# Six-phase transformer stack of quantised FFNs, attention and top-two mixture of experts

A Trainium2 kernel in raw Bass, and a series of changes to it. Each change is traced through the code, then its result is given.

The kernel keeps 4096 tokens of width 128 in `X` in SBUF and runs six phases over it: two runs of a block-quantised FFN, two attentions and two mixture-of-experts layers, each adding its result into `X`. The five engines have separate instruction streams, ordered by named semaphores with explicit counts, and four of them meet in `ended` after each phase. A mixture phase routes tokens in groups of four tiles, scatters their normalised rows with a destination index into `slots` in DRAM, and runs 72 expert tiles through a ring of four buffers. Each expert tile is transposed, multiplied with the weights that an id in `eid` selects, and scattered into `outs`, from where the rows are gathered and added with their router weights. PSUM banks are reused behind waits that follow their last reads.

## The inputs

The reference program's inputs, by name, type and shape:

~~~text
L0_attn_x: float32 [16, 256, 128]
L0_attn_Wqa: float32 [128, 64]
L0_attn_Wqb: float32 [64, 128]
L0_attn_Wkva: float32 [128, 32]
L0_attn_Wkvb: float32 [32, 64]
L0_attn_Wout: float32 [128, 128]
L0_attn_bout: float32 [128]
L0_ffn_w_gate: float32 [352, 128]
L0_ffn_w_up: float32 [352, 128]
L0_ffn_w_down: float32 [128, 352]
L1_attn_Wqkv: float32 [128, 384]
L1_attn_bqkv: float32 [384]
L1_attn_Wout: float32 [128, 128]
L1_attn_bout: float32 [128]
L1_ffn_router_w: float32 [8, 128]
L1_ffn_w_gate: float32 [8, 128, 512]
L1_ffn_w_up: float32 [8, 128, 512]
L1_ffn_w_down: float32 [8, 512, 128]
~~~

## The kernel

This version passes the check below. Parts that the changes do not touch are left out, as marked.

~~~python
from contextlib import ExitStack
import numpy as np
import concourse.bass as bass
from concourse import mybir
F32 = mybir.dt.float32
BF16 = mybir.dt.bfloat16
I32 = mybir.dt.int32
ALU = mybir.AluOpType
ACT = mybir.ActivationFunctionType
AX = mybir.AxisListType
P = 128
D = 128
B, S = 16, 256
NT = B * S // P
EPS = 1e-5
I0 = 352
BLK = 16
NBX, NBH = D // BLK, I0 // BLK
HC = [(0, 128), (128, 128), (256, 96)]
EXPO, HALF = 0x7F800000, 0x00400000
MAGIC = 1.5 * 2.0 ** 22
NUDGE = 1.0 - 2.0 ** -22
H, DH = 16, 8
SL = 64
QL, KVL = 64, 32
NEG = -1e30
NE, FF = 8, 512
FC = FF // P
GT = 4
NG = NT // GT
DR = D + 1
RING = 4
NS = 72
assert NS % RING == 0 and NS >= (2 * NT * P + NE * (P - 1)) // P
CR = 2
ROUND = 1.5 * 2.0 ** 23
def ds(start, n):
    return slice(start, start + n) if isinstance(start, int) else bass.ds(start, n)
class Chain:
    def __init__(self, eng, sem):
        self.eng, self.sem, self.base, self.n = eng, sem, 0, 0
# ... lines 42 to 44 left out
    def settle(self):
        self.wait_ge(self.sem, self.base + self.n)
    def wait_ge(self, sem, value):
        self.eng.wait_ge(sem, value)
# ... lines 49 to 54 left out
    def leave(self, passes):
        assert self.n == self.per_pass, (self.n, self.per_pass)
        self.base, self.n = self.start + passes * self.per_pass, 0
def quantise(nc, ch, src, t, cols, free=None, read=None):
    c = slice(*cols)
    b = slice(cols[0] // BLK, cols[1] // BLK)
# ... lines 61 to 80 left out
QD = 6
def dequantise(nc, out, t, cols, minus, done):
# ... lines 83 to 85 left out
    q = t["mg"][:, c]
    nc.gpsimd.tensor_tensor(q, t["xn"][:, c], t["mg"][:, c], ALU.subtract).then_inc(minus[0], 1)
    nc.gpsimd.wait_ge(*minus)
    nc.gpsimd.tensor_tensor(out[:, c].rearrange("p (n k) -> p n k", k=BLK), q.rearrange("p (n k) -> p n k", k=BLK),
                            t["scale"][:, b].unsqueeze(2).broadcast_to([P, nb, BLK]), ALU.mult).then_inc(done, 1)
class Stats:
    def __init__(self, k):
        self.k = k
        self.var = k.sem("variances_ready")
        self.std = k.sem("square_roots_ready")
        self.ready = k.sem("statistics_ready")
    def vector(self, eng, ch, phase):
        k, v = self.k, self.k.nc.vector
        me, ve, mo, vo = (k.bn[:, :, c] for c in (1, 2, 4, 5))
        ch.did(v.tensor_tensor(k.mean[:, :], me, mo, ALU.add))
        ch.did(v.tensor_tensor(k.nt[:, :], me, mo, ALU.subtract))
        ch.run(v.tensor_tensor(k.veps[:, :], ve, vo, ALU.add))
        ch.did(v.tensor_scalar(k.mean[:, :], k.mean[:, :], 0.5, None, ALU.mult))
        ch.did(v.tensor_scalar(k.veps[:, :], k.veps[:, :], 1.0 / D, EPS, ALU.mult, ALU.add))
        ch.run(v.tensor_tensor(k.nt[:, :], k.nt[:, :], k.nt[:, :], ALU.mult))
        v.scalar_tensor_tensor(k.veps[:, :], k.nt[:, :], 0.25, k.veps[:, :], ALU.mult, ALU.add).then_inc(self.var, 1)
        eng.wait_ge(self.std, phase + 1)
        ch.run(v.reciprocal(k.rstd[:, :], k.std[:, :]))
        ch.run(v.tensor_tensor(k.nt[:, :], k.rstd[:, :], k.rstd[:, :], ALU.mult))
        ch.run(v.tensor_tensor(k.nt[:, :], k.nt[:, :], k.veps[:, :], ALU.mult))
        ch.run(v.tensor_scalar(k.nt[:, :], k.nt[:, :], -0.5, 1.5, ALU.mult, ALU.add))
        ch.run(v.tensor_tensor(k.rstd[:, :], k.rstd[:, :], k.nt[:, :], ALU.mult))
        v.scalar_tensor_tensor(k.nmr[:, :], k.mean[:, :], -1.0, k.rstd[:, :], ALU.mult, ALU.mult).then_inc(self.ready, 1)
    def scalar(self, eng, phase):
        k = self.k
        eng.wait_ge(self.var, phase + 1)
        k.nc.scalar.activation(k.std[:, :], k.veps[:, :], ACT.Sqrt).then_inc(self.std, 1)
def bn_stats(k, tile):
    return k.nc.vector.bn_stats(k.bn[:, ds(tile, 1), :], k.X[:, ds(tile, 1), :])
def normalise(k, tile, out):
    return k.nc.vector.tensor_scalar(out, k.X[:, ds(tile, 1), :], k.mean[:, ds(tile, 1)],
                                     k.rstd[:, ds(tile, 1)], ALU.subtract, ALU.mult)
class Ffn:
    N = NT // 2
    XC, HC_, ALL = (0, 2 * D), (2 * D, 2 * D + 2 * I0), (0, 2 * D + 2 * I0)
    def __init__(self, k, run):
        self.k, self.run = k, run
        self.x0 = run * self.N
        self.q0 = run * (self.N + 2)
        self.s_xn = k.sem("ffn_xn")
        self.s_xn_read = k.sem("ffn_xn_read")
        self.s_rounded = k.sem("ffn_rounded")
        self.s_minus = k.sem("ffn_minus")
        self.s_scaled = k.sem("ffn_scaled")
        self.s_xqT_ps = k.sem("ffn_xqT_ps")
        self.s_xqT = k.sem("ffn_xqT")
        self.s_gu_ps = k.sem("ffn_gu_ps")
        self.s_silu = k.sem("ffn_silu")
        self.s_h = k.sem("ffn_h")
        self.s_hqT_ps = k.sem("ffn_hqT_ps")
        self.s_hqT = k.sem("ffn_hqT")
        self.s_y_ps = k.sem("ffn_y_ps")
        self.s_added = k.sem("ffn_added")
    def rounds(self, eng, fn, ch=None, per=0):
        n = self.N
        fn(0, True, False, False)
# ... lines 147 to 157 left out
    def cols(self, x, h):
        return self.ALL if x and h else self.XC if x else self.HC_
    def vector(self, eng, ch):
        k, v = self.k, self.k.nc.vector
        x0, q0 = self.x0, self.q0
        def fn(z, x, h, back):
            if h:
                eng.wait_ge(self.s_silu, x0 + z - 1)
                v.tensor_tensor(k.xh[:, 2 * D:].rearrange("p (a b) -> p a b", a=2), k.sg[:, :, :],
                                k.PS[:, 2:4, 0:I0], ALU.mult).then_inc(self.s_h, 1)
                eng.wait_ge(self.s_h, x0 + z - 1)
            if x:
                eng.wait_ge(self.s_xn, x0 + z + 1)
            free = (self.s_scaled, q0 + z) if not isinstance(z, int) or z or self.run else None
            quantise(k.nc, ch, k.xh, k.qt, self.cols(x, h), free,
                     (self.s_xn_read, x0 + z + 1) if x else None).then_inc(self.s_rounded, 1)
            if back:
                self.add(eng, z - 3)
        self.rounds(eng, fn, ch, QD)
        self.add(eng, self.N - 1)
    def add(self, eng, i):
        k, v = self.k, self.k.nc.vector
        eng.wait_ge(self.s_y_ps, self.x0 + i + 1)
        v.scalar_tensor_tensor(k.X[:, ds(2 * i, 2), :], k.PS[:, 7, 0:256].rearrange("p (a b) -> p a b", a=2),
                               0.5, k.X[:, ds(2 * i, 2), :], ALU.mult, ALU.add).then_inc(self.s_added, 1)
        eng.wait_ge(self.s_added, self.x0 + i + 1)
        for j in range(2):
            bn_stats(k, 2 * i + j)
    def gpsimd(self, eng, ch):
        k = self.k
        x0, q0 = self.x0, self.q0
        def fn(z, x, h, back):
            eng.wait_ge(self.s_rounded, q0 + z + 1)
            if x and (not isinstance(z, int) or z or self.run):
                eng.wait_ge(self.s_xqT_ps, x0 + z)
            if back or (h and self.run):
                eng.wait_ge(self.s_hqT_ps, x0 + z - 2)
            dequantise(k.nc, k.xhq, k.qt, self.cols(x, h), (self.s_minus, q0 + z + 1), self.s_scaled)
        self.rounds(eng, fn)
    def tensor(self, eng):
        k, t = self.k, self.k.nc.tensor
        x0, q0 = self.x0, self.q0
        def fn(z, x, h, back):
# ... lines 201 to 211 left out
            if x:
                eng.wait_ge(self.s_xqT, x0 + z + 1)
                if not isinstance(z, int) or z or self.run:
                    eng.wait_ge(self.s_h, x0 + z)
                for j in range(2):
                    for w, bank in ((0, 0), (1, 2)):
# ... lines 218 to 220 left out
            if h:
                eng.wait_ge(self.s_hqT, x0 + z - 1)
                if back:
                    eng.wait_ge(self.s_added, x0 + z - 2)
                for j in range(2):
                    for c, (o, w) in enumerate(HC):
                        last = t.matmul(k.PS[:, 7, j * D:(j + 1) * D], k.hqT[0:w, j, c, :], k.wdT[0:w, c, :],
                                        start=c == 0, stop=c == 2)
                last.then_inc(self.s_y_ps, 1)
        self.rounds(eng, fn)
    def scalar(self, eng):
        k, s = self.k, self.k.nc.scalar
        x0, n = self.x0, self.N
        def normalised(i):
            for j in range(2):
                ins = s.activation(k.xh[:, j * D:(j + 1) * D], k.X[:, ds(2 * i + j, 1), :].squeeze(1), ACT.Identity,
                                   bias=k.nmr[:, ds(2 * i + j, 1)], scale=k.rstd[:, ds(2 * i + j, 1)])
            ins.then_inc(self.s_xn, 1)
        eng.wait_ge(self.k.sem("statistics_ready"), self.phase + 1)
        normalised(0)
        def fn(z, x, h, back):
            if x:
                if not (isinstance(z, int) and z == n - 1):
                    eng.wait_ge(self.s_xn_read, x0 + z + 1)
                    normalised(z + 1)
                eng.wait_ge(self.s_xqT_ps, x0 + z + 1)
                if not isinstance(z, int) or z or self.run:
                    eng.wait_ge(self.s_gu_ps, x0 + z)
                s.activation(k.xqT[:, :], k.PS[:, 4, 0:256], ACT.Copy).then_inc(self.s_xqT, 1)
            if h:
                eng.wait_ge(self.s_hqT_ps, x0 + z - 1)
                if back:
                    eng.wait_ge(self.s_y_ps, x0 + z - 2)
                s.activation(k.hqT[:, :, 0:2, :].rearrange("p a b c -> p a (b c)"), k.PS[:, 5:7, 0:256], ACT.Copy)
                s.activation(k.hqT[0:96, :, 2, :], k.PS[0:96, 5:7, 256:384], ACT.Copy).then_inc(self.s_hqT, 1)
            if x:
                eng.wait_ge(self.s_gu_ps, x0 + z + 1)
                if not isinstance(z, int) or z or self.run:
                    eng.wait_ge(self.s_h, x0 + z)
                s.activation(k.sg[:, :, :], k.PS[:, 0:2, 0:I0], ACT.Silu).then_inc(self.s_silu, 1)
        self.rounds(eng, fn)
class Attention:
    def __init__(self, k, name, low_rank):
        self.k, self.low = k, low_rank
        self.G = 4 if low_rank else H
        self.copies = 2 if low_rank else 1
        self.KP = self.G * self.copies * SL // P
        self.NK0 = P if low_rank else S
        self.scale = DH ** -0.5 if low_rank else float(np.float32(1.0 / np.sqrt(D)))
        self.s_xn = k.sem(name + "_xn")
        self.s_xnT_ps = k.sem(name + "_xnT_ps")
        self.s_xnT = k.sem(name + "_xnT")
        self.s_low_ps = k.sem(name + "_low_ps")
        self.s_low = k.sem(name + "_low")
        self.s_proj_ps = k.sem(name + "_proj_ps")
        self.s_r = k.sem(name + "_r")
        self.s_v = k.sem(name + "_v")
        self.s_split_q = k.sem(name + "_split_q")
        self.s_split_k = k.sem(name + "_split_k")
        self.s_stT_ps = k.sem(name + "_stT_ps")
        self.s_stT = k.sem(name + "_stT")
        self.s_nat_ps = k.sem(name + "_nat_ps")
        self.s_nat_read = k.sem(name + "_nat_read")
        self.s_m = k.sem(name + "_m")
        self.s_s_ps = k.sem(name + "_s_ps")
        self.s_p = k.sem(name + "_p")
        self.s_pv = k.sem(name + "_pv")
        self.s_heads = k.sem(name + "_heads")
        self.s_back_ps = k.sem(name + "_back_ps")
        self.s_o = k.sem(name + "_o")
        self.s_oT_ps = k.sem(name + "_oT_ps")
        self.s_oT = k.sem(name + "_oT")
        self.s_y_ps = k.sem(name + "_y_ps")
        self.s_added = k.sem(name + "_added")
        self.s_rope = k.sem(name + "_rope")
        self.s_zero = k.sem(name + "_zero")
        self.s_pool = k.sem(name + "_pool")
        self.before, self.bank = None, 4
    ORDER = [(1, "split"), (2, "s", 0), (2, "s", 1), (2, "s", 2), (2, "pv", 0), (2, "s", 3), (2, "s", 4), (2, "pv", 1),
# ... lines 300 to 303 left out
    BUFFERED = ("s", "nat", "stk", "back")
# ... lines 305 to 348 left out
    def tensor(self, eng):
        k, t = self.k, self.k.nc.tensor
        G, KP = self.G, self.KP
        eng.wait_ge(self.s_zero, 3)
        eng.wait_ge(self.s_pool, 1)
        def fn(name, a, b, p):
# ... lines 355 to 449 left out
            elif name == "y":
                eng.wait_ge(self.s_oT, b + 1)
                wo, bo = (k.wout0, k.bout0) if self.low else (k.wout1, k.bout1)
                for j in range(2):
                    y = k.PS[:, 2, 256 + j * D:256 + (j + 1) * D]
                    t.matmul(y, k.oT[:, j * P:(j + 1) * P], wo[:, :], start=True, stop=False)
                    last = t.matmul(y, k.ones[0:1, :], bo[0:1, :], start=False, stop=True)
                last.then_inc(self.s_y_ps, 1)
        self.walk(eng, fn)
    def scalar(self, eng):
        k, s = self.k, self.k.nc.scalar
        KP = self.KP
        eng.wait_ge(self.s_zero, 3)
        def fn(name, a, b, p):
            if name == "xT":
                eng.wait_ge(self.s_xnT_ps, b + 1)
                if self.later(b):
                    eng.wait_ge(self.s_proj_ps, b)
                s.activation(k.xnT[:, :], k.PS[:, 0, 0:S], ACT.Copy).then_inc(self.s_xnT, 1)
            elif name == "low" and self.low:
                eng.wait_ge(self.s_low_ps, b + 1)
                s.activation(k.low[:, :], k.PS[0:QL + KVL, 1, 0:S], ACT.Copy).then_inc(self.s_low, 1)
            elif name == "proj":
                G = self.G
# ... lines 474 to 477 left out
                n = (H + G) * DH
                s.activation(k.r0[:, :, 0:n], k.PS[:, 0:2, 0:n], ACT.Copy).then_inc(self.s_r, 1)
                if self.later(b, 2):
                    eng.wait_ge(self.s_pv, 4 * (b - 1))
# ... lines 482 to 504 left out
            elif name == "evac":
# ... lines 506 to 508 left out
                s.activation(k.heads[:, 2 * a:2 * a + 2, :], k.PS[:, 2 + a, :].rearrange("p (g t) -> p g t", g=2),
                             ACT.Copy).then_inc(self.s_heads, 1)
            elif name == "oT":
                eng.wait_ge(self.s_oT_ps, b + 1)
                s.activation(k.oT[:, :], k.PS[:, 2, 0:S], ACT.Copy).then_inc(self.s_oT, 1)
        self.walk(eng, fn)
    def vector(self, eng, ch):
        k, v = self.k, self.k.nc.vector
        low = self.low
        v.memset(k.qs[:, :, :].bitcast(F32), 0.0).then_inc(self.s_zero, 1)
        v.memset(k.vt[:, :, :, :], 0.0).then_inc(self.s_zero, 1)
        eng.wait_ge(self.s_zero, 2)
        v.memset(k.vt[:, :, :, DH:DH + 1], 1.0).then_inc(self.s_zero, 1)
        qs = k.qs[:, :, :].rearrange("p a (h s d) -> p (a h) s d", s=8, d=DH)
        def fn(name, a, b, p):
            if name == "xT":
                if self.later(b):
                    eng.wait_ge(self.s_xnT_ps, b)
                for j in range(2):
                    last = normalise(k, 2 * b + j, k.xn[:, j, :])
                last.then_inc(self.s_xn, 1)
            elif name == "split":
                eng.wait_ge(self.s_r, b + 1)
# ... lines 532 to 585 left out
            elif name == "add":
                eng.wait_ge(self.s_y_ps, b + 1)
                v.tensor_tensor(k.X[:, ds(2 * b, 2), :], k.X[:, ds(2 * b, 2), :],
                                k.PS[:, 2, 256:512].rearrange("p (a c) -> p a c", a=2), ALU.add).then_inc(self.s_added, 1)
                eng.wait_ge(self.s_added, b + 1)
                for j in range(2):
                    bn_stats(k, 2 * b + j)
        per = (4 if low else 0) + 6 + 1 + 1
        self.walk(eng, fn, ch, per)
    def gpsimd(self, eng, ch):
        k, g = self.k, self.k.nc.gpsimd
        G, C = self.G, self.copies
# ... lines 598 to 635 left out
                ch.did(g.tensor_tensor(dk[:, j], dk[:, j], slot(j, 1)[:, :, 0, :], ALU.subtract))
            ch.settle()
            ch.did(copy(slot(0, 2), dk[:, 0].unsqueeze(2).broadcast_to([P, G, C, DH])))
            ch.settle()
            copy(slot(1, 2), dk[:, 1].unsqueeze(2).broadcast_to([P, G, C, DH])).then_inc(self.s_split_k, 1)
        self.walk(eng, fn, ch, 15)
class Moe:
    def __init__(self, k, name, run):
        self.k, self.run = k, run
        self.s_xn = k.sem(name + "_xn")
        self.s_xnT_ps = k.sem(name + "_xnT_ps")
        self.s_xnT = k.sem(name + "_xnT")
        self.s_lg_ps = k.sem(name + "_lg_ps")
        self.s_lg = k.sem(name + "_lg")
        self.s_top = k.sem(name + "_top")
        self.s_e = k.sem(name + "_e")
        self.s_mask = k.sem(name + "_mask")
        self.s_rank_ps = k.sem(name + "_rank_ps")
        self.s_eid = k.sem(name + "_eid")
        self.s_row = k.sem(name + "_row")
        self.s_xT_ps = k.sem(name + "_xT_ps")
        self.s_xT = k.sem(name + "_xT")
        self.s_gate_ps = k.sem(name + "_gate_ps")
        self.s_silu = k.sem(name + "_silu")
        self.s_up_ps = k.sem(name + "_up_ps")
        self.s_h = k.sem(name + "_h")
        self.s_hT_ps = k.sem(name + "_hT_ps")
        self.s_hT = k.sem(name + "_hT")
        self.s_y_ps = k.sem(name + "_y_ps")
        self.s_y = k.sem(name + "_y")
        self.s_half = k.sem(name + "_half")
        self.s_added = k.sem(name + "_added")
        self.s_reg = k.sem(name + "_reg")
        self.sc0, self.ga0 = run * 32 * (NT // RING), run * 16 * (NG // RING)
        self.ld0, self.st0 = run * 16 * (NS // RING + 1), run * 16 * (NS // RING)
        self.s_sc = [k.sem(f"moe_scattered_{i}") for i in range(RING)]
        self.s_ld = [k.sem(f"moe_loaded_{i}") for i in range(RING)]
        self.s_st = [k.sem(f"moe_stored_{i}") for i in range(RING)]
        self.s_ga = [k.sem(f"moe_gathered_{i}") for i in range(RING)]
    def tensor(self, eng):
        k, t = self.k, self.k.nc.tensor
        with eng.Fori(0, NG) as g:
            eng.wait_ge(self.s_xn, g + 1)
            eng.wait_ge(self.s_top, g + 1)
            for j in range(GT):
                last = t.transpose(k.PS[:, 0, j * P:(j + 1) * P], k.xn4[:, j, :], k.ident[:, :])
            last.then_inc(self.s_xnT_ps, 1)
            eng.wait_ge(self.s_xnT, g + 1)
            for j in range(GT):
                last = t.matmul(k.PS[:, 1, j * NE:(j + 1) * NE], k.xnTg[:, j * P:(j + 1) * P], k.rw[:, :],
                                start=True, stop=True)
            last.then_inc(self.s_lg_ps, 1)
        eng.wait_ge(self.s_mask, 1)
        t.matmul(k.PS[:, 2, 0:NT * NE], k.before[:, :], k.chosen[:, :], start=True, stop=True)
        t.matmul(k.PS[:, 3, 0:NT * NE], k.onesb[:, :], k.chosen[:, :], start=True, stop=True).then_inc(self.s_rank_ps, 1)
        eng.sem_inc(self.s_hT_ps, CR)
        eng.sem_inc(self.s_y_ps, CR)
        eng.wait_ge(self.s_eid, 1)
        eng.wait_ge(self.s_top, NG + 1)
        def expert(n):
            return t.value_load(k.eid[0:1, ds(n, 1)], min_val=0, max_val=NE - 1)
        def xT(n, r, before, back):
            eng.wait_ge(self.s_ld[r], self.ld0 + 16 * before + 16)
            if back:
                eng.wait_ge(self.s_xT, n - 1)
            t.transpose(k.PS[:, 7 * (r % 2), 0:P], k.xs[:, r, 0:D], k.ident[:, :]).then_inc(self.s_xT_ps, 1)
        def up(n, p, w, e):
            if w == 0:
                eng.wait_ge(self.s_xT, n + 1)
                eng.wait_ge(self.s_silu, n - 1 + CR)
            else:
                eng.wait_ge(self.s_h, n - 1 + CR)
            t.matmul(k.PS[:, 1 + 2 * p + w, :], k.xTs[:, p, :], k.wgu[:, w, ds(e, 1), :].squeeze(1),
                     start=True, stop=True).then_inc((self.s_gate_ps, self.s_up_ps)[w], 1)
        xT(0, 0, 0, False)
        xT(1, 1, 0, False)
        e0 = expert(0)
        up(0, 0, 0, e0)
        up(0, 0, 1, e0)
        with eng.Fori(0, NS // RING) as m:
            for u in range(RING):
                i, p = RING * m + u, u % 2
                e1 = expert(i + 1)
                up(i + 1, 1 - p, 0, e1)
                eng.wait_ge(self.s_h, i + 1 + CR)
                eng.wait_ge(self.s_hT, i + CR)
                for c in range(FC):
                    last = t.transpose(k.PS[:, 5, c * P:(c + 1) * P], k.hs[:, p, c * P:(c + 1) * P], k.ident[:, :])
                last.then_inc(self.s_hT_ps, 1)
                up(i + 1, 1 - p, 1, e1)
                e = expert(i)
                eng.wait_ge(self.s_hT, i + 1 + CR)
                eng.wait_ge(self.s_y, i + CR)
                for c in range(FC):
                    last = t.matmul(k.PS[:, 6, 0:D], k.hTs[:, p, c * P:(c + 1) * P], k.wdn[:, ds(e, 1), c, :].squeeze(1),
                                    start=c == 0, stop=c == FC - 1)
                last.then_inc(self.s_y_ps, 1)
                xT(i + 2, (u + 2) % RING, m + (u + 2) // RING, True)
    def scalar(self, eng):
        k, s = self.k, self.k.nc.scalar
        with eng.Fori(0, NG) as g:
            eng.wait_ge(self.s_xnT_ps, g + 1)
            s.activation(k.xnTg[:, :], k.PS[:, 0, :], ACT.Copy).then_inc(self.s_xnT, 1)
        eng.wait_ge(self.s_lg, 1)
        s.activation(k.ex[:, :, :], k.lg[:, :, :], ACT.Exp).then_inc(self.s_e, 1)
        eng.sem_inc(self.s_silu, CR)
        eng.sem_inc(self.s_hT, CR)
        def xT(n, p, back):
            eng.wait_ge(self.s_xT_ps, n + 1)
            if back:
                eng.wait_ge(self.s_up_ps, n - 1)
            s.activation(k.xTs[:, p, :], k.PS[:, 7 * p, 0:P], ACT.Copy).then_inc(self.s_xT, 1)
        def silu(n, p):
            eng.wait_ge(self.s_gate_ps, n + 1)
            eng.wait_ge(self.s_h, n - 1 + CR)
            s.activation(k.sgs[:, p, :], k.PS[:, 1 + 2 * p, :], ACT.Silu).then_inc(self.s_silu, 1)
        xT(0, 0, False)
        xT(1, 1, False)
        silu(0, 0)
        with eng.Fori(0, NS // RING) as m:
            for u in range(RING):
                i, p = RING * m + u, u % 2
                silu(i + 1, 1 - p)
                eng.wait_ge(self.s_hT_ps, i + 1 + CR)
                eng.wait_ge(self.s_y_ps, i - 1 + CR)
                s.activation(k.hTs[:, p, :], k.PS[:, 5, :], ACT.Copy).then_inc(self.s_hT, 1)
                xT(i + 2, p, True)
    def vector(self, eng, ch):
        k, v = self.k, self.k.nc.vector
        for s, n in ((self.s_top, 1), (self.s_h, CR), (self.s_y, CR)):
            eng.sem_inc(s, n)
        with eng.Fori(0, NG) as g:
            for j in range(GT):
                last = normalise(k, g * GT + j, k.xn4[:, j, :])
            last.then_inc(self.s_xn, 1)
            eng.wait_ge(self.s_lg_ps, g + 1)
            v.tensor_copy(k.lg[:, ds(g * GT, GT), :],
                          k.PS[:, 1, 0:GT * NE].rearrange("p (a b) -> p a b", b=NE)).then_inc(self.s_top, 1)
        eng.wait_ge(self.s_top, NG + 1)
        self.route(eng, ch)
        def rows(m):
            for u in range(RING):
                t = RING * m + u
                if not isinstance(m, int):
                    eng.wait_ge(self.s_sc[u], self.sc0 + 32 * m)
                for r in range(2):
                    normalise(k, t, k.xr[:, u, r, 0:D])
                v.tensor_copy(k.xr[:, u, :, D].bitcast(I32), k.dest[:, :, ds(t, 1)].squeeze(2))
                v.tensor_copy(k.ix[:, u, :], k.pos[:, :, ds(t, 1)].squeeze(2)).then_inc(self.s_row, 1)
        rows(0)
        with eng.Fori(1, NT // RING) as m:
            rows(m)
        def h(n, p):
            eng.wait_ge(self.s_silu, n + 1 + CR)
            eng.wait_ge(self.s_up_ps, n + 1)
            eng.wait_ge(self.s_hT_ps, n - 1 + CR)
            v.tensor_tensor(k.hs[:, p, :], k.sgs[:, p, :], k.PS[:, 2 + 2 * p, :], ALU.mult).then_inc(self.s_h, 1)
        def tiles(m):
            for u in range(RING):
                i, p = RING * m + u, u % 2
                h(i + 1, 1 - p)
                eng.wait_ge(self.s_y_ps, i + 1 + CR)
                if not isinstance(m, int) or self.run:
                    eng.wait_ge(self.s_st[u], self.st0 + 16 * m)
                v.tensor_copy(k.ys[:, u, :], k.PS[:, 6, 0:D]).then_inc(self.s_y, 1)
        h(0, 0)
        tiles(0)
        with eng.Fori(1, NS // RING) as m:
            tiles(m)
        with eng.Fori(0, NG // RING) as m:
            for u in range(RING):
                eng.wait_ge(self.s_ga[u], self.ga0 + 16 * m + 16)
                t0 = (RING * m + u) * GT
                for r, sem in ((0, self.s_half), (1, self.s_added)):
                    for j in range(GT):
                        x = k.X[:, ds(t0 + j, 1), :].squeeze(1)
                        v.scalar_tensor_tensor(x, k.yr[:, u, j, r, :], k.wt[:, r, ds(t0 + j, 1)], x,
                                               ALU.mult, ALU.add).then_inc(sem, 1)
                    eng.wait_ge(sem, t0 + GT)
                for j in range(GT):
                    bn_stats(k, t0 + j)
    def route(self, eng, ch):
# ... lines 818 to 821 left out
        ch.run(v.tensor_reduce(k.mx[:, :], lg, AX.X, ALU.max))
        v.tensor_tensor(lg, lg, bc(k.mx[:, :]), ALU.subtract).then_inc(self.s_lg, 1)
        eng.wait_ge(self.s_e, 1)
        iota = k.iota[:, :].unsqueeze(1).broadcast_to([P, NT, NE])
        src = ex
# ... lines 827 to 836 left out
        chosen = k.chosen[:, :].rearrange("p (t e) -> p t e", e=NE)
        v.tensor_tensor(chosen, oh[:, 0, :, :], oh[:, 1, :, :], ALU.add).then_inc(self.s_mask, 1)
        ch.run(v.tensor_tensor(k.mx[:, :], k.top[:, 0, :], k.top[:, 1, :], ALU.add))
        ch.run(v.reciprocal(k.mx[:, :], k.mx[:, :]))
        ch.run(v.tensor_scalar(k.mx[:, :], k.mx[:, :], 0.5, None, ALU.mult))
        for r in range(2):
            ch.did(v.tensor_tensor(k.wt[:, r, :], k.top[:, r, :], k.mx[:, :], ALU.mult))
        eng.wait_ge(self.s_rank_ps, 1)
        a, b = k.ex, k.ex2
        tot = k.lg[:, :, :]
# ... lines 847 to 865 left out
        ch.run(v.tensor_reduce(k.eidf[0:1, :], k.cmp[0:1, :, :], AX.X, ALU.add))
        v.tensor_scalar(k.eid[0:1, :], k.eidf[0:1, :], NE - 1.0, None, ALU.min).then_inc(self.s_eid, 1)
        ch.run(v.tensor_tensor(e1, e0, nt, ALU.subtract))
        ch.run(v.tensor_scalar(e1, e1, float(P), None, ALU.mult))
# ... lines 870 to 876 left out
        ch.run(v.tensor_copy(k.pos[:, :, :], k.top[:, :, :]))
    def gpsimd(self, eng, ch):
        k, g = self.k, self.k.nc.gpsimd
        for u in range(RING):
            if self.run:
                eng.wait_ge(self.s_ld[u], self.ld0)
        for t in range(NT):
            u = t % RING
            eng.wait_ge(self.s_row, t + 1)
            for r in range(2):
                g.indirect_dma_start(k.slots, bass.IndirectOffsetOnAxis(ap=k.ix[:, u, r:r + 1], axis=0),
                                     k.xr[:, u, r, :], None).then_inc(self.s_sc[u], 16)
        for i in range(NS):
            u = i % RING
            eng.wait_ge(self.s_y, i + 1 + CR)
            g.indirect_dma_start(k.outs, bass.IndirectOffsetOnAxis(ap=k.xs[:, u, D:D + 1].bitcast(I32), axis=0),
                                 k.ys[:, u, :], None).then_inc(self.s_st[u], 16)
    def sync(self, sp):
        k = self.k
        for u in range(RING):
            sp.wait_ge(self.s_sc[u], self.sc0 + 32 * (NT // RING))
        for u in range(RING):
            sp.dma_start(k.xs[:, u, :], k.slots[u * P:(u + 1) * P, :]).then_inc(self.s_ld[u], 16)
        with sp.Fori(0, NS // RING) as m:
            for u in range(RING):
                i = RING * m + u
                sp.wait_ge(self.s_xT_ps, i + 1)
                sp.wait_ge(self.s_st[u], self.st0 + 16 * m + 16)
                sp.dma_start(k.xs[:, u, :], k.slots[ds((i + RING) * P, P), :]).then_inc(self.s_ld[u], 16)
        sp.wait_ge(self.s_h, NS + 1 + CR)
        for g in range(NG):
            u = g % RING
            if g >= RING:
                sp.wait_ge(self.s_added, (g - RING + 1) * GT)
            sp.dma_start(k.yr[:, u], k.outs[g * GT * P * 2:(g + 1) * GT * P * 2, :].rearrange(
                "(t p r) d -> p t (r d)", p=P, r=2)).then_inc(self.s_ga[u], 16)
        for u in range(RING):
            sp.wait_ge(self.s_ld[u], self.ld0 + 16 * (NS // RING) + 16)
class Core:
    def __init__(self, nc, ctx):
        self.nc, self.ctx, self.sems = nc, ctx, {}
        def sb(name, shape, dt=F32):
            return ctx.enter_context(nc.sbuf_tensor(name, shape, dt))
        self.X = sb("X", [P, NT, D])
# ... lines 921 to 949 left out
        self.kT = [sb(f"kT_{i}", [P, 8, S], BF16) for i in range(2)]
        self.vt = sb("v", [P, 4, H, 32])
        self.v = [self.vt[:, 0:2], self.vt[:, 2:4]]
        self.m, self.den = sb("m", [P, 2, H]), sb("den", [P, 2 * H])
        self.pt = sb("pt", [P, 4, 2, 512])
        self.heads = self.wraw[:, 0:1024].rearrange("p (g t) -> p g t", g=4)
        self.o, self.oT = sb("o", [P, 2, D]), sb("oT", [P, S])
        self.rw, self.wgu = sb("rw", [P, NE]), sb("wgu", [P, 2, NE, FF])
        self.wdn = sb("wdn", [P, NE, FC, D])
        self.xn4, self.xnTg = sb("xn4", [P, GT, D]), sb("xnTg", [P, GT * P])
        self.lg, self.ex, self.ex2 = (sb(n, [P, NT, NE]) for n in ("lg", "ex", "ex2"))
        self.key, self.oh = sb("key", [P, NT, NE]), sb("oh", [P, 2, NT, NE])
        self.chosen, self.before = sb("chosen", [P, NT * NE], BF16), sb("before", [P, P], BF16)
        self.onesb = sb("onesb", [P, P], BF16)
        self.mx, self.top, self.wt = sb("mx", [P, NT]), sb("top", [P, 2, NT]), sb("wt", [P, 2, NT])
        self.iota, self.tiles = sb("iota", [P, NE]), sb("tiles", [1, NS + 2])
        self.small, self.cmp = sb("small", [P, 3, NE]), sb("cmp", [1, NS + 2, NE])
        self.eidf, self.eid = sb("eidf", [1, NS + 2]), sb("eid", [1, NS + 2], I32)
        self.pos, self.ix = sb("pos", [P, 2, NT], I32), sb("ix", [P, RING, 2], I32)
        self.xr, self.dest = sb("xr", [P, RING, 2, DR]), sb("dest", [P, 2, NT], I32)
        self.xs, self.ys = sb("xs", [P, RING, DR]), sb("ys", [P, RING, D])
        self.yr = self.pt[:, :, :, :].rearrange("p u a (b r d) -> p u (a b) r d", r=2, d=D)
        self.xTs = sb("xTs", [P, 2, P])
        self.sgs, self.hs, self.hTs = (self.pt[:, i, :, :] for i in range(3))
        self.empty = sb("empty", [P, RING * DR])
        self.slots = nc.dram_tensor("slots", ((NS + RING) * P, DR), F32, kind="Internal").ap()
        self.outs = nc.dram_tensor("outs", ((2 * NT + RING) * P, D), F32, kind="Internal").ap()
        self.PS = ctx.enter_context(nc.psum_tensor("PS", [P, 8, 512], F32))
    def sem(self, name):
        if name not in self.sems:
            self.sems[name] = self.ctx.enter_context(self.nc.semaphore(name))
        return self.sems[name]
NPH = 6
def build(nc, a, out):
    with ExitStack() as ctx:
        k = Core(nc, ctx)
        s_zero, s_slots = k.sem("empty_slots_loaded"), k.sem("slots_emptied")
        s_x, s_w, s_out = k.sem("x_loaded"), k.sem("weights_loaded"), k.sem("stored")
        s_wz, s_wq, s_wTp, s_wT = k.sem("w_zeroed"), k.sem("w_quantised"), k.sem("w_transposed"), k.sem("w_copied")
        s_w2, s_wr, s_wm = k.sem("later_weights_loaded"), k.sem("w_rounded"), k.sem("w_minus")
        s_vec, s_pool, s_masks = k.sem("vector_chain"), k.sem("pool_chain"), k.sem("masks_ready")
        s_phase = k.sem("phase_ended")
        kinds = [Ffn(k, 0), Attention(k, "attn0", True), Ffn(k, 1), Moe(k, "moe0", 0),
                 Attention(k, "attn1", False), Moe(k, "moe1", 1)][:NPH]
        for i, ph in enumerate(kinds):
            ph.phase = i
        stats = Stats(k)
        ENGINES = 4
        NLOAD = 24
        def ended(eng, i):
            eng.drain().then_inc(s_phase, 1)
            eng.wait_ge(s_phase, ENGINES * (i + 1))
        block = ctx.enter_context(nc.Block())
        @block.sync
        def _(sp):
            n = 0
            def load(dst, src):
                nonlocal n
                sp.dma_start(dst, src).then_inc(s_w if n < NW_FIRST else s_w2, 16)
                n += 1
            def empty_slots():
                sl = k.slots.rearrange("(n p) d -> n p d", p=P)
                for i in range(0, NS + RING, RING):
                    sp.dma_start(sl[i:i + RING].rearrange("n p d -> p n d"),
                                 k.empty[:, :].rearrange("p (n d) -> p n d", d=DR)).then_inc(s_slots, 16)
            xt = a["L0_attn_x"].rearrange("(t p) d -> p t d", p=P)
            sp.dma_start(k.X[:, :, :], xt).then_inc(s_x, 16)
            sp.wait_ge(s_wz, 1)
            for w, name in enumerate(("L0_ffn_w_gate", "L0_ffn_w_up")):
                for c, (o, m) in enumerate(HC):
                    load(k.wraw[0:m, (3 * w + c) * P:(3 * w + c + 1) * P], a[name][o:o + m, :])
            load(k.wraw[:, 6 * P:6 * P + I0], a["L0_ffn_w_down"])
            load(k.ident[:, :], a["ident"])
            load(k.mload[:, 0, :], a["mask_u"])
# ... lines 1024 to 1037 left out
            load(k.rw[:, :], a["router_t"])
            load(k.iota[:, :], a["iota"])
            load(k.tiles[:, :], a["tiles"])
            load(k.dest[:, :, :], a["dest"])
            load(k.wgu[:, 0], a["L1_ffn_w_gate"].rearrange("e d f -> d e f"))
            load(k.wgu[:, 1], a["L1_ffn_w_up"].rearrange("e d f -> d e f"))
            for e in range(NE):
                load(k.wdn[:, e], a["L1_ffn_w_down"][e].rearrange("(c p) d -> p c d", p=P))
            assert n == NW_FIRST + NW_LOADS, n
            sp.dma_start(k.empty[:, :], a["empty"]).then_inc(s_zero, 16)
            sp.wait_ge(s_zero, 16)
            empty_slots()
            sp.wait_ge(s_w2, 16 * NW_LOADS)
            for ph in kinds:
                if isinstance(ph, Moe):
                    ph.sync(sp)
                    if ph.run == 0:
                        empty_slots()
                        sp.wait_ge(s_slots, 2 * 16 * (NS + RING) // RING)
            sp.wait_ge(s_phase, ENGINES * NPH)
            sp.dma_start(out.rearrange("(t p) d -> p t d", p=P), k.X[:, :, :]).then_inc(s_out, 16)
            sp.wait_ge(s_out, 16)
        @block.gpsimd
        def _(pool):
            nc.gpsimd.memset(k.wraw[:, :], 0.0).then_inc(s_wz, 1)
            nc.gpsimd.memset(k.ones[:, :], 1.0)
            pool.wait_ge(s_wr, 1)
            dequantise(nc, k.wq, k.qt, (0, k.NW), (s_wm, 1), s_wq)
            ch = Chain(pool, s_pool)
            for i, ph in enumerate(kinds):
                if isinstance(ph, Moe):
                    pool.wait_ge(s_slots, (ph.run + 1) * 16 * (NS + RING) // RING)
                ph.gpsimd(pool, ch)
                ended(pool, i)
        @block.vector
        def _(dve):
            ch = Chain(dve, s_vec)
            dve.wait_ge(s_x, 16)
            with dve.Fori(0, NT // 8) as m:
                for j in range(8):
                    bn_stats(k, 8 * m + j)
            dve.wait_ge(s_w, 16 * NW_FIRST)
            quantise(nc, ch, k.wraw, k.qt, (0, k.NW)).then_inc(s_wr, 1)
            ch.did(nc.vector.tensor_copy(k.identb[:, :], k.ident[:, :]))
            ch.did(nc.vector.tensor_copy(k.maskU[:, :], k.mload[:, 0, :]))
            ch.did(nc.vector.tensor_scalar(k.before[:, :], k.mload[:, 0, :], 0.0, None, ALU.is_lt))
            ch.did(nc.vector.memset(k.onesb[:, :], 1.0))
            nc.vector.tensor_copy(k.maskL[:, :], k.mload[:, 1, :]).then_inc(s_masks, 1)
            dve.wait_ge(s_wTp, 1)
            for w in range(2):
                for c, (o, m) in enumerate(HC):
                    ch.did(nc.vector.tensor_copy(k.wguT[:, w, o:o + m], k.PS[:, w, c * P:c * P + m]))
            for c, (o, m) in enumerate(HC):
                last = nc.vector.tensor_copy(k.wdT[0:m, c, :], k.PS[0:m, 2, c * P:(c + 1) * P])
            last.then_inc(s_wT, 1)
            for i, ph in enumerate(kinds):
                if i == 1:
                    dve.wait_ge(s_w2, 16 * NW_LOADS)
                stats.vector(dve, ch, i)
                ph.vector(dve, ch)
                ended(dve, i)
        @block.scalar
        def _(act):
            for i, ph in enumerate(kinds):
                stats.scalar(act, i)
                ph.scalar(act)
                ended(act, i)
        @block.tensor
        def _(pe):
            pe.wait_ge(s_w, 16 * NW_FIRST)
            pe.wait_ge(s_wq, 1)
            for w in range(2):
                for c in range(3):
                    nc.tensor.transpose(k.PS[:, w, c * P:(c + 1) * P], k.wq[:, (3 * w + c) * P:(3 * w + c + 1) * P],
                                        k.ident[:, :])
            for c, (o, m) in enumerate(HC):
                last = nc.tensor.transpose(k.PS[0:m, 2, c * P:(c + 1) * P], k.wq[:, 6 * P + o:6 * P + o + m], k.ident[:, :])
            last.then_inc(s_wTp, 1)
            pe.wait_ge(s_wT, 1)
            for i, ph in enumerate(kinds):
                if i == 1:
                    pe.wait_ge(s_masks, 1)
                    pe.wait_ge(s_w2, 16 * NW_LOADS)
                ph.tensor(pe)
                ended(pe, i)
NW_FIRST = 6 + 1 + 3
NW_LOADS = 8 + 4 + 6 + NE
_SHAPE = (B, S, D)
def kernel(**inputs):
# ... lines 1127 to 1134 left out
        arrays[n] = arrays[n].reshape(1, -1)
    kvb = arrays.pop("L0_attn_Wkvb")
    arrays["wkvb"] = _np.ascontiguousarray(kvb.reshape(KVL, -1, 2).transpose(0, 2, 1).reshape(KVL, -1))
    arrays["router_t"] = _np.ascontiguousarray(arrays.pop("L1_ffn_router_w").T)
    f = _np.float32
    arrays["ident"] = _np.eye(P, dtype=f)
    arrays["mask_u"] = _np.triu(_np.full((P, P), NEG, f), 1)
    arrays["mask_l"] = _np.tril(_np.full((P, P), NEG, f), -1)
    arrays["iota"] = _np.tile(_np.arange(NE, dtype=f), (P, 1))
    arrays["dest"] = (2 * _np.arange(NT * P, dtype=_np.int32).reshape(NT, P).T[:, None, :]
                      + _np.arange(2, dtype=_np.int32)[None, :, None])
    empty = _np.zeros((P, RING, DR), dtype=_np.int32)
    empty[:, :, D] = 2 * NT * P + _np.arange(RING * P, dtype=_np.int32).reshape(RING, P).T
    arrays["empty"] = empty.view(_np.float32).reshape(P, -1)
    arrays["tiles"] = _np.arange(NS + 2, dtype=f).reshape(1, -1)
    inv = (f(1.0) / _np.power(f(10000.0), _np.arange(0, DH, 2, dtype=f) / f(DH))).astype(f)
    ang = _np.outer(_np.arange(S, dtype=f), inv).astype(f)
    for n, fn in (("cos", _np.cos), ("sin", _np.sin)):
        tab = _np.repeat(fn(ang).astype(f), 2, axis=1)
        arrays[n] = _np.ascontiguousarray(tab.reshape(2, P, DH).transpose(1, 0, 2))
    args = {n: nc.dram_tensor(f"in_{n}", x.shape, _mybir.dt.from_np(x.dtype), kind="ExternalInput").ap()
            for n, x in arrays.items()}
    out = nc.dram_tensor("out_0", (B * S, D), _mybir.dt.float32, kind="ExternalOutput").ap()
# ... lines 1158 to 1161 left out
~~~

## The check

Each version is built for the chip and then run in the instruction-level simulator with its race detector on. The run must end, and the outputs must be finite and agree with the reference within bounds. A version can fail by a data race (a PSUM bank conflict among them), a semaphore race, a deadlock, NaN or inf, wrong values, a read of memory that it has not written, or a refusal by the build. The simulator fills memory that was never written with NaN and refuses most reads of bytes that still belong to an earlier tile.

## Change 1, to the kernel above

This one passes the check and is taken as given; a later change starts from it.

~~~diff
--- before.py
+++ after.py
@@ -983,7 +983,7 @@
 def build(nc, a, out):
     with ExitStack() as ctx:
         k = Core(nc, ctx)
-        s_zero, s_slots = k.sem("empty_slots_loaded"), k.sem("slots_emptied")
+        s_zero, s_slots = k.sem("zeros_ready"), k.sem("slots_zeroed")
         s_x, s_w, s_out = k.sem("x_loaded"), k.sem("weights_loaded"), k.sem("stored")
         s_wz, s_wq, s_wTp, s_wT = k.sem("w_zeroed"), k.sem("w_quantised"), k.sem("w_transposed"), k.sem("w_copied")
         s_w2, s_wr, s_wm = k.sem("later_weights_loaded"), k.sem("w_rounded"), k.sem("w_minus")
~~~

## Change 2, on top of change 1

~~~diff
--- before.py
+++ after.py
@@ -908,7 +908,7 @@
             u = g % RING
             if g >= RING:
                 sp.wait_ge(self.s_added, (g - RING + 1) * GT)
-            sp.dma_start(k.yr[:, u], k.outs[g * GT * P * 2:(g + 1) * GT * P * 2, :].rearrange(
+            sp.dma_start(k.yr[:, u], k.outs[1 + g * GT * P * 2:1 + (g + 1) * GT * P * 2, :].rearrange(
                 "(t p r) d -> p t (r d)", p=P, r=2)).then_inc(self.s_ga[u], 16)
         for u in range(RING):
             sp.wait_ge(self.s_ld[u], self.ld0 + 16 * (NS // RING) + 16)
@@ -971,15 +971,15 @@
         self.yr = self.pt[:, :, :, :].rearrange("p u a (b r d) -> p u (a b) r d", r=2, d=D)
         self.xTs = sb("xTs", [P, 2, P])
         self.sgs, self.hs, self.hTs = (self.pt[:, i, :, :] for i in range(3))
-        self.empty = sb("empty", [P, RING * DR])
+        self.zero = sb("zero", [P, 4 * DR])
         self.slots = nc.dram_tensor("slots", ((NS + RING) * P, DR), F32, kind="Internal").ap()
-        self.outs = nc.dram_tensor("outs", ((2 * NT + RING) * P, D), F32, kind="Internal").ap()
+        self.outs = nc.dram_tensor("outs", (2 * NT * P + 1, D), F32, kind="Internal").ap()
         self.PS = ctx.enter_context(nc.psum_tensor("PS", [P, 8, 512], F32))
     def sem(self, name):
         if name not in self.sems:
             self.sems[name] = self.ctx.enter_context(self.nc.semaphore(name))
         return self.sems[name]
-NPH = 6
+NPH = 4
 def build(nc, a, out):
     with ExitStack() as ctx:
         k = Core(nc, ctx)
@@ -1007,11 +1007,11 @@
                 nonlocal n
                 sp.dma_start(dst, src).then_inc(s_w if n < NW_FIRST else s_w2, 16)
                 n += 1
-            def empty_slots():
+            def zero_slots():
                 sl = k.slots.rearrange("(n p) d -> n p d", p=P)
-                for i in range(0, NS + RING, RING):
-                    sp.dma_start(sl[i:i + RING].rearrange("n p d -> p n d"),
-                                 k.empty[:, :].rearrange("p (n d) -> p n d", d=DR)).then_inc(s_slots, 16)
+                for i in range(0, NS + RING, 4):
+                    sp.dma_start(sl[i:i + 4].rearrange("n p d -> p n d"),
+                                 k.zero[:, :].rearrange("p (n d) -> p n d", d=DR)).then_inc(s_slots, 16)
             xt = a["L0_attn_x"].rearrange("(t p) d -> p t d", p=P)
             sp.dma_start(k.X[:, :, :], xt).then_inc(s_x, 16)
             sp.wait_ge(s_wz, 1)
@@ -1044,21 +1044,21 @@
             for e in range(NE):
                 load(k.wdn[:, e], a["L1_ffn_w_down"][e].rearrange("(c p) d -> p c d", p=P))
             assert n == NW_FIRST + NW_LOADS, n
-            sp.dma_start(k.empty[:, :], a["empty"]).then_inc(s_zero, 16)
-            sp.wait_ge(s_zero, 16)
-            empty_slots()
+            sp.wait_ge(s_zero, 1)
+            zero_slots()
             sp.wait_ge(s_w2, 16 * NW_LOADS)
             for ph in kinds:
                 if isinstance(ph, Moe):
                     ph.sync(sp)
                     if ph.run == 0:
-                        empty_slots()
-                        sp.wait_ge(s_slots, 2 * 16 * (NS + RING) // RING)
+                        zero_slots()
+                        sp.wait_ge(s_slots, 2 * 16 * (NS + RING) // 4)
             sp.wait_ge(s_phase, ENGINES * NPH)
             sp.dma_start(out.rearrange("(t p) d -> p t d", p=P), k.X[:, :, :]).then_inc(s_out, 16)
             sp.wait_ge(s_out, 16)
         @block.gpsimd
         def _(pool):
+            nc.gpsimd.memset(k.zero[:, :], 0.0).then_inc(s_zero, 1)
             nc.gpsimd.memset(k.wraw[:, :], 0.0).then_inc(s_wz, 1)
             nc.gpsimd.memset(k.ones[:, :], 1.0)
             pool.wait_ge(s_wr, 1)
@@ -1066,7 +1066,7 @@
             ch = Chain(pool, s_pool)
             for i, ph in enumerate(kinds):
                 if isinstance(ph, Moe):
-                    pool.wait_ge(s_slots, (ph.run + 1) * 16 * (NS + RING) // RING)
+                    pool.wait_ge(s_slots, (ph.run + 1) * 16 * (NS + RING) // 4)
                 ph.gpsimd(pool, ch)
                 ended(pool, i)
         @block.vector
@@ -1141,11 +1141,8 @@
     arrays["mask_u"] = _np.triu(_np.full((P, P), NEG, f), 1)
     arrays["mask_l"] = _np.tril(_np.full((P, P), NEG, f), -1)
     arrays["iota"] = _np.tile(_np.arange(NE, dtype=f), (P, 1))
-    arrays["dest"] = (2 * _np.arange(NT * P, dtype=_np.int32).reshape(NT, P).T[:, None, :]
+    arrays["dest"] = (1 + 2 * _np.arange(NT * P, dtype=_np.int32).reshape(NT, P).T[:, None, :]
                       + _np.arange(2, dtype=_np.int32)[None, :, None])
-    empty = _np.zeros((P, RING, DR), dtype=_np.int32)
-    empty[:, :, D] = 2 * NT * P + _np.arange(RING * P, dtype=_np.int32).reshape(RING, P).T
-    arrays["empty"] = empty.view(_np.float32).reshape(P, -1)
     arrays["tiles"] = _np.arange(NS + 2, dtype=f).reshape(1, -1)
     inv = (f(1.0) / _np.power(f(10000.0), _np.arange(0, DH, 2, dtype=f) / f(DH))).astype(f)
     ang = _np.outer(_np.arange(S, dtype=f), inv).astype(f)
~~~

The change empties `slots` from a zeroed tile, makes row 0 of a shorter `outs` the destination of padding rows, shifts real rows by one, and sets `NPH` to 4. Two things are to be checked: whether `kinds[:NPH]` still runs every phase that the reference output includes, and whether scatters from `ys` that repeat row 0 of `outs` are ordered wherever they write the same bytes.

`kinds` lists six phases, and `[:NPH]` with 4 drops `attn1` and `moe1`, which both add into `k.X`. The output would lack their terms, but that shows only after the final store, behind `ENGINES * NPH` phase ends.

The token tiles fill 8192 of the 9216 rows of the 72 expert tiles, so 1024 of these rows keep index 0. Each tile has one expert, and by the bound in the `NS` assertion at most 71 tiles are used. If 71 are, their 896 spare rows exceed 7 × 127, so tile 70, the last used, holds padding; with fewer it is empty. Tiles 70 and 71 both write row 0 of `outs`.

Before a scatter into `outs` Pool waits only for `s_y`; the copy behind it waits for `s_st[u]`, which covers the scatter four tiles earlier. The Trainium skill's page "DMA: Bandwidth & Descriptors" says that sharing a queue does not order two DMAs. Neighbouring scatters race inside `moe0`, before the store. The race alone would not harm a chip, since the gather starts at row 1.

Verdict: it fails with a data race.

Result: the version failed with a data race.

~~~text
RaceCondition: Single-core race (core 0)
WRITE(outs) without proper synchronization with prior op WRITE(outs) that updates moe_stored_3 to 272, but this WRITE only waited on moe_stored_3 >= 256. Both are SDMA packets (numbered per (queue, engine) ring, over the whole run, in the order their producers registered them): prior is packets on SWDGE queue 0 (qPoolDynamic) engines 8,9,10,11,12,13,14,15 (#131 on engine 0); current is packets on SWDGE queue 0 (qPoolDynamic) engines 0,1,2,3,4,5,6,7,8,9,10,11,12,13,14,15 (#132 on engine 0): the two DMAs spray these bytes over their engines differently (or the simulator does not know which engin [cut]
[cut]
~~~

## Change 3, to the kernel above

~~~diff
--- before.py
+++ after.py
@@ -674,24 +674,33 @@
         self.s_ga = [k.sem(f"moe_gathered_{i}") for i in range(RING)]
     def tensor(self, eng):
         k, t = self.k, self.k.nc.tensor
-        with eng.Fori(0, NG) as g:
+        def transposes(g, u):
             eng.wait_ge(self.s_xn, g + 1)
-            eng.wait_ge(self.s_top, g + 1)
             for j in range(GT):
-                last = t.transpose(k.PS[:, 0, j * P:(j + 1) * P], k.xn4[:, j, :], k.ident[:, :])
+                last = t.transpose(k.PS[:, u, j * P:(j + 1) * P], k.xn4[:, u, j, :], k.ident[:, :])
             last.then_inc(self.s_xnT_ps, 1)
+        def logits(g, u):
             eng.wait_ge(self.s_xnT, g + 1)
+            eng.wait_ge(self.s_top, g - 1 + CR)
             for j in range(GT):
-                last = t.matmul(k.PS[:, 1, j * NE:(j + 1) * NE], k.xnTg[:, j * P:(j + 1) * P], k.rw[:, :],
+                last = t.matmul(k.PS[:, 2 + u, j * NE:(j + 1) * NE], k.xnTg[:, u, j * P:(j + 1) * P], k.rw[:, :],
                                 start=True, stop=True)
             last.then_inc(self.s_lg_ps, 1)
+        transposes(0, 0)
+        with eng.Fori(0, NG // 2 - 1) as m:
+            for u in range(2):
+                transposes(2 * m + u + 1, 1 - u)
+                logits(2 * m + u, u)
+        transposes(NG - 1, 1)
+        logits(NG - 2, 0)
+        logits(NG - 1, 1)
         eng.wait_ge(self.s_mask, 1)
         t.matmul(k.PS[:, 2, 0:NT * NE], k.before[:, :], k.chosen[:, :], start=True, stop=True)
         t.matmul(k.PS[:, 3, 0:NT * NE], k.onesb[:, :], k.chosen[:, :], start=True, stop=True).then_inc(self.s_rank_ps, 1)
         eng.sem_inc(self.s_hT_ps, CR)
         eng.sem_inc(self.s_y_ps, CR)
         eng.wait_ge(self.s_eid, 1)
-        eng.wait_ge(self.s_top, NG + 1)
+        eng.wait_ge(self.s_top, NG + CR)
         def expert(n):
             return t.value_load(k.eid[0:1, ds(n, 1)], min_val=0, max_val=NE - 1)
         def xT(n, r, before, back):
@@ -713,9 +722,9 @@
         up(0, 0, 0, e0)
         up(0, 0, 1, e0)
         with eng.Fori(0, NS // RING) as m:
+            e1 = expert(RING * m + 1)
             for u in range(RING):
                 i, p = RING * m + u, u % 2
-                e1 = expert(i + 1)
                 up(i + 1, 1 - p, 0, e1)
                 eng.wait_ge(self.s_h, i + 1 + CR)
                 eng.wait_ge(self.s_hT, i + CR)
@@ -723,19 +732,23 @@
                     last = t.transpose(k.PS[:, 5, c * P:(c + 1) * P], k.hs[:, p, c * P:(c + 1) * P], k.ident[:, :])
                 last.then_inc(self.s_hT_ps, 1)
                 up(i + 1, 1 - p, 1, e1)
-                e = expert(i)
+                xT(i + 2, (u + 2) % RING, m + (u + 2) // RING, True)
+                if u == 0:
+                    e = expert(i)
+                e2 = expert(i + 2) if u + 1 < RING else None
                 eng.wait_ge(self.s_hT, i + 1 + CR)
                 eng.wait_ge(self.s_y, i + CR)
                 for c in range(FC):
                     last = t.matmul(k.PS[:, 6, 0:D], k.hTs[:, p, c * P:(c + 1) * P], k.wdn[:, ds(e, 1), c, :].squeeze(1),
                                     start=c == 0, stop=c == FC - 1)
                 last.then_inc(self.s_y_ps, 1)
-                xT(i + 2, (u + 2) % RING, m + (u + 2) // RING, True)
+                e, e1 = e1, e2
     def scalar(self, eng):
         k, s = self.k, self.k.nc.scalar
-        with eng.Fori(0, NG) as g:
-            eng.wait_ge(self.s_xnT_ps, g + 1)
-            s.activation(k.xnTg[:, :], k.PS[:, 0, :], ACT.Copy).then_inc(self.s_xnT, 1)
+        with eng.Fori(0, NG // 2) as m:
+            for u in range(2):
+                eng.wait_ge(self.s_xnT_ps, 2 * m + u + 1)
+                s.activation(k.xnTg[:, u, :], k.PS[:, u, :], ACT.Copy).then_inc(self.s_xnT, 1)
         eng.wait_ge(self.s_lg, 1)
         s.activation(k.ex[:, :, :], k.lg[:, :, :], ACT.Exp).then_inc(self.s_e, 1)
         eng.sem_inc(self.s_silu, CR)
@@ -762,16 +775,25 @@
                 xT(i + 2, p, True)
     def vector(self, eng, ch):
         k, v = self.k, self.k.nc.vector
-        for s, n in ((self.s_top, 1), (self.s_h, CR), (self.s_y, CR)):
+        for s, n in ((self.s_top, CR), (self.s_h, CR), (self.s_y, CR)):
             eng.sem_inc(s, n)
-        with eng.Fori(0, NG) as g:
+        def tokens(g, u):
             for j in range(GT):
-                last = normalise(k, g * GT + j, k.xn4[:, j, :])
+                last = normalise(k, g * GT + j, k.xn4[:, u, j, :])
             last.then_inc(self.s_xn, 1)
+        def copied(g, u):
             eng.wait_ge(self.s_lg_ps, g + 1)
             v.tensor_copy(k.lg[:, ds(g * GT, GT), :],
-                          k.PS[:, 1, 0:GT * NE].rearrange("p (a b) -> p a b", b=NE)).then_inc(self.s_top, 1)
-        eng.wait_ge(self.s_top, NG + 1)
+                          k.PS[:, 2 + u, 0:GT * NE].rearrange("p (a b) -> p a b", b=NE)).then_inc(self.s_top, 1)
+        tokens(0, 0)
+        tokens(1, 1)
+        with eng.Fori(0, NG // 2 - 1) as m:
+            for u in range(2):
+                copied(2 * m + u, u)
+                tokens(2 * m + u + 2, u)
+        copied(NG - 2, 0)
+        copied(NG - 1, 1)
+        eng.wait_ge(self.s_top, NG + CR)
         self.route(eng, ch)
         def rows(m):
             for u in range(RING):
@@ -956,7 +978,7 @@
         self.o, self.oT = sb("o", [P, 2, D]), sb("oT", [P, S])
         self.rw, self.wgu = sb("rw", [P, NE]), sb("wgu", [P, 2, NE, FF])
         self.wdn = sb("wdn", [P, NE, FC, D])
-        self.xn4, self.xnTg = sb("xn4", [P, GT, D]), sb("xnTg", [P, GT * P])
+        self.xn4, self.xnTg = sb("xn4", [P, 2, GT, D]), sb("xnTg", [P, 2, GT * P])
         self.lg, self.ex, self.ex2 = (sb(n, [P, NT, NE]) for n in ("lg", "ex", "ex2"))
         self.key, self.oh = sb("key", [P, NT, NE]), sb("oh", [P, 2, NT, NE])
         self.chosen, self.before = sb("chosen", [P, NT * NE], BF16), sb("before", [P, P], BF16)
~~~

The change double-buffers the router loop of `Moe` over `xn4`, `xnTg` and PSUM banks, issues `xT(i + 2)` earlier, and carries expert registers between tiles. Two things are to be checked: whether every reuse of a half of `xn4`, `xnTg` or a router bank follows its last reader under the new `s_top` counts, and whether `e` and `e1` hold the experts of tiles `i` and `i + 1` throughout.

Call transposes and logits of group g T(g) and L(g). The tensor engine issues T0, T1, L0, T2, L1 up to T7, L6, L7. L(g) waits for scalar copy g, so T(g+2), behind it, finds its bank read. `tokens(g+2)` follows `copied(g)`, which waits for L(g), so T(g) has read that `xn4` half. Scalar copy g+2 waits for T(g+2); the Trainium skill's TensorE page has matmuls complete in program order, so L(g) has read its `xnTg` half. `s_top` starts at 2 and stands at g+1 after `copied(g-2)`, exactly `g - 1 + CR`, so the router bank is free. Eight copies make 10, `NG + CR`.

At `u == 0`, `e` and `e1` are the experts of tiles 4m and 4m+1. The rotation gives 4m+1 and 4m+2, then 4m+2 and 4m+3, then 4m+3 and 4m+4; the next trip reloads both.

The moved `xT(i + 2)` stays one per tile and keeps its wait on `s_xT`. Its load needs the transpose and the scatter of tile i−2, whose down matmuls were issued earlier, so no circle forms.

Verdict: it passes the check.

Result: the version passed the check.

## Change 4, on top of change 3

~~~diff
--- before.py
+++ after.py
@@ -700,7 +700,7 @@
         eng.sem_inc(self.s_hT_ps, CR)
         eng.sem_inc(self.s_y_ps, CR)
         eng.wait_ge(self.s_eid, 1)
-        eng.wait_ge(self.s_top, NG + CR)
+        eng.wait_ge(self.s_top, NG + 1)
         def expert(n):
             return t.value_load(k.eid[0:1, ds(n, 1)], min_val=0, max_val=NE - 1)
         def xT(n, r, before, back):
~~~

The change lowers the `s_top` value that the tensor engine awaits after `s_eid` from `NG + CR` to `NG + 1`. Two things are to be checked: whether the waits on `s_mask` and `s_eid` already place every router copy into `lg` before the tensor engine's later PSUM writes, and whether `s_eid` alone orders the write of `eid` before the first `value_load`.

Vector adds `CR`, which is 2, to `s_top`, and eight `copied` calls add 1 each, so it ends at 10. The changed wait falls from 10 to 9. Vector itself runs `eng.wait_ge(self.s_top, NG + CR)` before `self.route`, and the increment of `s_mask` sits inside `route`. The tensor engine waits for `s_mask` before its rank matmuls into banks 2 and 3, the banks that the last two copies read. All eight copies have thus completed before any of its later PSUM writes, and `s_top` already stands at 10 when it reaches the lowered wait.

`eid` is written by the `v.tensor_scalar` that carries `.then_inc(self.s_eid, 1)`. The update attached to that instruction fires on its completion. The tensor engine executes `eng.wait_ge(self.s_eid, 1)` before `e0 = expert(0)`, its first `value_load`. `s_top` took its last value before `route` began, so it ordered nothing about `eid` at 10 either. The lowered wait removes no ordering that is in use.

Verdict: it passes the check.

Result: the version passed the check.

## Change 5, to the kernel above

~~~diff
--- before.py
+++ after.py
@@ -723,7 +723,10 @@
                     last = t.transpose(k.PS[:, 5, c * P:(c + 1) * P], k.hs[:, p, c * P:(c + 1) * P], k.ident[:, :])
                 last.then_inc(self.s_hT_ps, 1)
                 up(i + 1, 1 - p, 1, e1)
-                e = expert(i)
+                xT(i + 2, (u + 2) % RING, m + (u + 2) // RING, True)
+                if u == 0:
+                    e = expert(i)
+                e2 = expert(i + 2) if u + 1 < RING else None
                 eng.wait_ge(self.s_hT, i + 1 + CR)
                 eng.wait_ge(self.s_y, i + CR)
                 for c in range(FC):
~~~

The change inserts an `xT(i + 2, ...)` call before the down matmuls, loads `e` only when `u == 0`, and loads a further register `e2`. Two things are to be checked: whether `e` selects tile `i`'s expert in `wdn` at every `u`, and whether each tile gets exactly one transpose and one `s_xT_ps` increment, given the `xT` call that ends the loop body.

`e` is loaded only at `u == 0`, and no line rotates it; `e2` is never read. At `u` 1 to 3 the down matmuls use the expert of tile 4m, which is wrong wherever an expert changes inside a trip. At `u == 0` it is right.

The loop body still ends with its own `xT(i + 2, ...)`, so each step transposes tile i+2 twice. In the first step the inserted call writes tile 2 into bank 0 and raises `s_xT_ps` from 2 to 3. That releases scalar's `xT(2, 0, True)`, which reads bank 0 and raises `s_xT` to 3 when done. The tensor engine's down matmuls wait for `s_hT`, raised by the scalar copy just before that read. The trailing call then waits for the same load, already landed, and for `s_xT` at 1, long reached, and writes bank 0 again.

Nothing orders this write after the read. The Trainium skill's PSUM page names such a pair a bank collision on hardware. It arises at `u == 0`, before any stale `e` is used.

Verdict: it fails with a data race.

Result: the version failed with a data race.

~~~text
PsumBankConflict: PSUM bank conflict (core 0): PE WRITE(PS) and the earlier Activation READ(PS) both use PSUM bank 0, partitions 0-31, and nothing orders them: the earlier instruction is Activation instruction #563 and engine PE is only synchronized with Activation instructions through #562. Two engines may not access one 2048-byte PSUM bank within the same 32-partition quadrant at the same time, reads included and whether or not their bytes overlap (here partitions 0-127 on Activation and 0-127 on PE): the bank is one single-ported RAM per partition and the hardware does not arbitrate. On trn2 the NEFF runs to completion and NRT reports TRAINIUM_NC_ERROR_TYPE_PSUM_COLLISION (NRT_EXEC_COMPLETED_WITH_ERR, code 1004), a colliding read can return corrupted data and a colliding Activation or DVE write is mostly dropped; measured for every pairing of a PE write, an Activation read or write and a DVE read or write in one block, clean across quadrants and across banks. Order the two with a semaphore wait, or put them on different banks. (neuron-cc's scheduler fences such pairs, in a pass concourse does not run; Tile serializes the accesses to each PSUM bank.)
[cut]
~~~

## Change 6, on top of change 3

~~~diff
--- before.py
+++ after.py
@@ -722,9 +722,9 @@
         up(0, 0, 0, e0)
         up(0, 0, 1, e0)
         with eng.Fori(0, NS // RING) as m:
-            e1 = expert(RING * m + 1)
             for u in range(RING):
                 i, p = RING * m + u, u % 2
+                e1 = expert(i + 1)
                 up(i + 1, 1 - p, 0, e1)
                 eng.wait_ge(self.s_h, i + 1 + CR)
                 eng.wait_ge(self.s_hT, i + CR)
~~~

The change moves the load of `e1` from before the unrolled `u` loop into it, so that `expert(i + 1)` is read for every tile. Two things are to be checked: whether `e`, taken from `e1` by the rotation, still holds tile `i`'s expert when the down matmuls use it, and whether the tensor engine's registers suffice for the additional `value_load` results.

The body ends with `e, e1 = e1, e2`, and `e` is loaded directly only at `u == 0`, as the expert of tile 4m. The new line sets `e1` to the expert of i+1 at the top of each step and leaves `e` alone. At `u == 0` `e1` is the expert of 4m+1, and the rotation hands it to `e` for `u == 1`, where i is 4m+1. There `e1` becomes 4m+2, which `e` holds at `u == 2`; then 4m+3, held at `u == 3`. The load replaces a value equal to the rotated `e2`, since both read `eid` at the same index and `eid` is fixed after `s_eid`. The `None` left by `u == 3` is overwritten before use. The largest index is 72, inside the 74 entries.

For registers, a step needs `e`, `e1` and `e2`, three values, as in the version it starts from. A trip makes four loads for `e1`, one for `e` and three for `e2`. That is eight, the number that the kernel above makes with `expert(i + 1)` and `expert(i)` at each of four steps.

Verdict: it passes the check.

Result: the version passed the check.
